# A change to a kernel

A Trainium2 kernel in raw Bass. Each change is traced through the code before it is run; then its result is given, and at the end why.

## The inputs

From the reference program:

~~~python
kernel_name = 'mk_prb_d2_jaxref_r8_999e2d'
~~~

The reference program's inputs, by name, type and shape:

~~~text
L0_attn_x: float32 [4, 512, 128]
L0_attn_Wq: float32 [128, 128]
L0_attn_Wk: float32 [128, 128]
L0_attn_Wv: float32 [128, 128]
L0_attn_Wo: float32 [128, 128]
L0_attn_bo: float32 [128]
L0_ffn_w_gate: int32 [384, 128]
L0_ffn_w_up: int32 [384, 128]
L0_ffn_w_down: int32 [128, 384]
L1_attn_w_qkv: float32 [3072, 128]
L1_attn_w_out: float32 [128, 1024]
L1_attn_b_out: float32 [128]
L1_ffn_g1: float32 [128]
L1_ffn_g2: float32 [128]
L1_ffn_w_down: float32 [128, 64]
L1_ffn_wq: float32 [64, 64]
L1_ffn_wk: float32 [64, 64]
L1_ffn_wv: float32 [64, 64]
L1_ffn_w_up: float32 [64, 128]
L1_ffn_router_w: float32 [128, 8]
L1_ffn_w1: float32 [8, 128, 256]
L1_ffn_w2: float32 [8, 256, 128]
L1_ffn_w3: float32 [8, 128, 256]
~~~

## The kernel

This version passes the check below. Parts that the changes do not touch are left out, as marked.

~~~python
from contextlib import ExitStack
import concourse.bass as bass
from concourse import mybir
import numpy as np
F32 = mybir.dt.float32
BF16 = mybir.dt.bfloat16
I32 = mybir.dt.int32
U32 = mybir.dt.uint32
ALU = mybir.AluOpType
ACT = mybir.ActivationFunctionType
AX = mybir.AxisListType
P = 128
BATCH, N, D = 4, 512, 128
T = N // P
H = 16
HD0, HD1, HDH = 8, 4, 64
HIDDEN = 384
FC0 = HIDDEN // P
EXPERTS, F = 8, 256
FC1 = F // P
BLOCK = 16
LEVELS = 4
LN_EPS, RMS_EPS, H_EPS = 1e-5, 1e-5, 1e-8
W_SCALE = 1.0 / 127.0
NEG = -1e30
R, C = 2, H // 2
G, GH = 4, 4
SLOT = 64
MROW = 48
Q_PARTS = (0, 1, 2, 0, 1, 0)
K_PARTS = (0, 0, 0, 1, 1, 2)
XT = T + 2
UNITS = G * XT // 2
SOFT = GH * T
P_RING = 6
L0_AT = 5
OT_AT = 6
MT_AT = 3
# ... lines 39 to 45 stand in the diff
def sharing(place):
    return [BANK + 2 * place, BANK + 2 * place + 1] if place < BANK else [(place - BANK) // 2]
ST_BANKS, O_T_BANKS, O_BANK = (0, 1, 2), ((3, 3), (3, 5)), 6
def smax_bank(a, n):
    early, late = (((0, 1, 2), (4, 5)), ((2, 3), ()))[a]
    banks = early if n < AHEAD[a] else late
    return banks[n % len(banks)]
def mt_bank(a, g):
    return (3 if g < 1 else 7, 3 if g < 2 else 7)[a]
SPREAD_BANK, HOUT_BANK = 7, 4
NORM0_AT = 34
ENDINGS = {1: ("asum",)}
for _t in range(T):
    ENDINGS.update({4 + 6 * _t: ("spread", _t, 0), 6 + 6 * _t: ("spread", _t, 1), 9 + 6 * _t: ("hout", _t)})
def pieces_at(u):
    g = u // 3 + 1
    if g >= G:
        return []
    return projections(g)[4 * (u % 3):4 * (u % 3 + 1)]
def projections(g):
    if g == 0:
        return [("hqk", 0, cc, side, 0) for cc in range(2) for side in range(2)] + \
            [("hv", 0, tp) for tp in range(T // 2)] + \
            [("hqk", 0, cc, side, 1) for cc in range(2) for side in range(2)] + [("hv", 0, XT // 2 - 1)]
    return [("hqk", g, cc, side, ext) for cc in range(2) for side in range(2) for ext in range(2)] + \
        [("hv", g, tp) for tp in range(XT // 2)]
def in_turn(pieces, steps):
    order = []
    for k in range(max(len(pieces), len(steps))):
        order += [("piece", p) for p in pieces[k:k + 1]] + [("step", n) for n in steps[k:k + 1]]
    return order
def maximum_beside(a, n):
    k = n - BESIDE_FROM[a] + AHEAD[a]
    return [k] if AHEAD[a] <= k < MAXIMA else []
def last_turn(a):
    return BESIDE_FROM[a] + MAXIMA - AHEAD[a] + MT_AT - 1
def maxima_at(u):
    if u < MAX1_FROM:
        return [], []
# ... lines 85 to 90 stand in the diff
    def output(e, tiles=range(T)):
        return [("output", e, t) for t in tiles]
# ... lines 93 to 99 stand in the diff
    pieces = both(4) + both(5)
    assert 2 * len(pieces) <= AHEAD[0]
    for k, piece in enumerate(pieces):
        places["max", 2 * k + 1] = [piece]
    places.update({
        "out0": hidden(6, 0) + output(5, (0, 1)), "norm1": hidden(6, 1) + output(5, (2, 3)),
        "xn1T": hidden(7, 0) + output(6, (0, 1)), "square": hidden(7, 1) + output(6, (2, 3)),
        "hT": output(7),
# ... lines 108 to 114 stand in the diff
    def begin(section):
        state.update(plan={}, uses=[0] * PLACES, signals=[0] * PLACES, order=[])
        plans[section] = (state["plan"], state["uses"], state["signals"])
    def use(place, *key, signalled=True):
        order = state["order"]
        since = order[len(order) - order[::-1].index(place):] if place in order else order
        shared = {o: state["uses"][o] for o in sharing(place) if o in since or place not in order}
        state["uses"][place] += 1
        state["signals"][place] += signalled
        order.append(place)
# ... lines 125 to 131 stand in the diff
        for item in BESIDE.get(place, []) if on else []:
            expert(*item)
    def maxima(a, n):
        g, i = divmod(n, SOFT)
        use(BANK + smax_bank(a, n), "smax", a, g, i)
        if g and i == MT_AT:
            use(BANK + mt_bank(a, g - 1), "mT", a, g - 1)
    def attention(a):
        for n in range(MAXIMA + LAG):
            g, i = divmod(n, SOFT)
            if g < G:
                use(BANK + ST_BANKS[n % len(ST_BANKS)], "st", a, g, i)
            if i == LAG and g < G:
                use(BANK + O_T_BANKS[a][g % 2], "oT", a, g, signalled=False)
            for k in maximum_beside(a, n):
                maxima(a, k)
            if n == last_turn(a):
                use(BANK + mt_bank(a, G - 1), "mT", a, G - 1)
            if g and i == OT_AT:
                use(BANK + O_BANK, "o", a, g - 1)
            if a == 1 and n in ENDINGS:
                ending(*ENDINGS[n])
        use(BANK + O_BANK, "o", a, G - 1)
    def ending(kind, *piece):
        if kind != "hout":
            use(BANK + SPREAD_BANK, kind, *piece)
        elif piece[0] == 0:
            use(BANK + HOUT_BANK, "hout")
    def junction(b, n):
        if n:
            use(BANK + 2, "xnT")
        if b:
            use(BANK + O_BANK, "aoT", 1)
        if n:
            use(0, "rope", 0)
        if b:
            use(BANK + 4, "up1")
        if n:
            use(BANK + 3, "v0")
            use(3, "rope", 1)
# ... lines 172 to 180 stand in the diff
        beside(on, "ffn")
        for n in range(AHEAD[0]):
            maxima(0, n)
            beside(on, ("max", n))
        attention(0)
        use(BANK + 0, "out0")
        use(BANK + O_BANK, "aoT", 0)
        beside(on, "out0")
        beside(on, "norm1")
# ... lines 190 to 198 stand in the diff
        for key in projections(0):
            use(3, *key)
        for u in range(UNITS + 2):
            if u < UNITS:
                use(0, "hs", u)
                early, late = maxima_at(u)
                for n in early:
                    maxima(1, n)
            if u >= 2 and (u - 2) % 3 == 0:
                use(2, "hy", (u - 2) // 3, signalled=False)
            if u < UNITS:
                for kind, key in in_turn(pieces_at(u), late):
                    if kind == "piece":
                        use(3, *key)
                    else:
                        maxima(1, key)
        attention(1)
    begin("first")
    junction(False, True)
    head(False)
    begin("body")
    rest()
    junction(True, True)
    head(True)
    begin("last")
    rest()
    junction(True, False)
    for item in EXPERT_ORDER:
        expert(*item)
    return plans
PLANS = product_plan()
class Batch:
    def __init__(self, section, reg, ahead):
        self.section, self.reg, self.ahead = section, reg, ahead
    def count(self, per_batch, k):
        k += per_batch * self.ahead
        return k if self.section != "body" else self.reg * per_batch + k
    def plan_count(self, kind, place, k):
        first, body = PLANS["first"][kind][place], PLANS["body"][kind][place]
        if self.section == "first":
            return k
        if self.section == "last":
            return first + (BATCH - 1) * body + k
        return self.reg * body + (first + k)
RINGS = {"hqk", "hv"}
def ring_before(plan):
    reader = {"hqk": "act", "hv": "act"}
    last, found = {}, {}
    for key, (pair, *_) in plan.items():
        before = last.get(pair)
        found[key] = before is not None and reader.get(key[0], 0) == reader.get(before[0], 1)
        last[pair] = key
    return found
LAST_KIND = {section: ring_before(plan[0]) for section, plan in PLANS.items()}
def build(nc, dram, out):
    ctx = ExitStack()
    with ctx:
# ... lines 256 to 264 left out
        w = {name: sb("w_" + name, shape) for name, shape in RESIDENT.items()}
# ... lines 266 to 269 left out
        hidden = sb("hidden", [P, 2, P], BF16)
# ... lines 271 to 276 left out
        hT = sb("hT", [P, N])
# ... lines 278 to 308 left out
        w_int = {name: wide[:, i, 0:HIDDEN].bitcast(I32) for i, name in enumerate(("gate", "up", "down"))}
# ... lines 310 to 318 left out
        logit = sb("logit", [P, T, EXPERTS])
# ... lines 320 to 353 left out
        esilu_done = sem("esilu_done", EXPERTS * FC1)
# ... lines 355 to 370 left out
        def fill(b, *key):
            place, _, signal, _ = PLANS[b.section][0][key]
            return filled[place][0], b.plan_count(2, place, signal + 1)
        def drain(b, *key):
            place, use, _, _ = PLANS[b.section][0][key]
            return drained[place][0], b.plan_count(1, place, use + 1)
        def room(b, *key):
            place, use, _, shared = PLANS[b.section][0][key]
            held = 2 if key[0] in RINGS and use > 1 and LAST_KIND[b.section][key] else 1
            return [(place, use - held)] + list(shared.items())
# ... lines 381 to 384 left out
        def bank(b, *key):
            place, use, _, _ = PLANS[b.section][0][key]
            if place >= BANK:
                return place - BANK
            return 2 * place + (use % 2 if key[0] in RINGS else 0)
# ... lines 390 to 405 left out
        def beside(moe, place, do):
            for item in BESIDE.get(place, []) if moe else []:
                do(moe, *item)
# ... lines 409 to 412 left out
        def _(sp):
            x_v = dram["x"].rearrange("b (t p) d -> b p t d", p=P)
            out_v = out.rearrange("b (t p) d -> b p t d", p=P)
            def stack(b, a):
# ... lines 417 to 427 left out
                for sides in ((0,), (1,)) if a == 0 else ((0, 1),):
                    for part, done in enumerate((hi_done, mid_done, lo_done)):
# ... lines 430 to 460 left out
            def head(b, moe):
                stacks(b, 0)
                rows(b, 0)
                if moe:
                    store(moe, drain(moe, "ey", EXPERTS - 1))
# ... lines 466 to 477 left out
        def _(pool):
# ... lines 479 to 482 left out
            pool.memset(hidden[:, :, :], 0.0).then_inc(setup_pool[0], 1)
            pool.wait_ge(setup_pool[0], 5)
            for k, sign in enumerate((-1, 1)):
                pool.affine_select(out=hidden[:, k, :], in_=hidden[:, k, :], compare_op=ALU.is_ge, fill=NEG,
# ... lines 487 to 501 left out
            def head(b, moe):
# ... lines 503 to 519 left out
                for level in range(1, LEVELS + 1):
# ... lines 521 to 523 left out
                    for kind, (odd, power) in enumerate(((1, level), (0, level), (0, 0))):
# ... lines 525 to 559 left out
        def _(act):
# ... lines 561 to 574 left out
            def split_rest(b, k, src, side):
                act.wait_ge(*nth(rem_done, b, k + 1))
                act.activation(parts[:, side, 1, :], src, ACT.Copy).then_inc(mid_done[0], 1)
            def attention(b, a):
                for g in range(G):
                    for i in range(SOFT):
                        n = (a * G + g) * SOFT + i
                        width = N - (i % T) * P
                        act.wait_ge(*fill(b, "st", a, g, i))
                        act.wait_ge(*nth(pv_done, b, max(n - P_RING + 1, 0)))
                        act.activation(probs[:, n % P_RING, 0:width], psum[:, bank(b, "st", a, g, i), 0:width],
                                       ACT.Exp, scale=(1.0 / HD0, 1.0 / HD1 ** 0.5)[a])\
                            .then_inc(*frees(b, "st", a, g, i))
                        if i == LAG and g:
                            output(b, a, g - 1)
                output(b, a, G - 1)
            def take_ao(b, a):
                act.wait_ge(*fill(b, "aoT", a))
                act.activation(aoT[:, :], psum[:, bank(b, "aoT", a), :], ACT.Copy).then_inc(*frees(b, "aoT", a))
            def output(b, a, g):
                act.wait_ge(*nth(pv_done, b, (a * G + g + 1) * SOFT))
                if g:
                    act.wait_ge(*fill(b, "o", a, g - 1))
                act.activation(o_sb[:, :], psum[:, bank(b, "oT", a, g), :], ACT.Copy).then_inc(*frees(b, "oT", a, g))
            def expert(b, kind, e, *piece):
                if kind == "output" or piece[1] == 0:
                    return
                fc = piece[0]
                act.wait_ge(*fill(b, "ehid", e, fc))
                if e:
                    act.wait_ge(*drain(b, "ehid", e - 1, fc))
                elif fc:
                    act.wait_ge(*nth(acc_done, b, 1))
                act.activation(esilu[fc], psum[:, bank(b, "ehid", e, fc), :], ACT.Silu)\
                    .then_inc(esilu_done[0], 1)
            def junction(b, after):
                if after:
                    act.wait_ge(*fill(after, "xnT"))
                    act.activation(xnT[:, :], psum[:, bank(after, "xnT"), :], ACT.Copy)\
                        .then_inc(*frees(after, "xnT"))
                if b:
                    take_ao(b, 1)
                if after:
                    act.wait_ge(*fill(after, "v0"))
                    act.activation(v_aug[:, :, :, 0:HD0],
                                   psum[:, bank(after, "v0"), :].rearrange("p (t h d) -> p t h d", t=T, h=H),
                                   ACT.Copy).then_inc(*frees(after, "v0"))
                    split(after, 0, rot[:, 0, :], 0)
                if b:
                    act.wait_ge(*fill(b, "tT"))
                    act.activation(hT[:, :], psum[:, bank(b, "tT"), :], ACT.Copy, scale=w["g2"][:, 0:1])\
# ... lines 626 to 638 stand in the diff
                    if f >= 2:
                        act.wait_ge(*drain(b, "ffn", f - 2))
                    act.activation(silu[f % 2], psum[:, bank(b, "ffn", f), :], ACT.Silu, scale=W_SCALE)\
                        .then_inc(silu_done[0], 1)
                beside(moe, "ffn", expert)
                for n in range(AHEAD[0]):
                    beside(moe, ("max", n), expert)
                attention(b, 0)
                take_ao(b, 0)
                beside(moe, "out0", expert)
                beside(moe, "norm1", expert)
                act.wait_ge(*fill(b, "xn1T"))
                act.activation(xn1T[:, :], psum[:, bank(b, "xn1T"), :], ACT.Copy).then_inc(*frees(b, "xn1T"))
                beside(moe, "xn1T", expert)
                beside(moe, "square", expert)
                act.wait_ge(in_rest[0], 16 * len(REST))
                act.wait_ge(*fill(b, "hT"))
                act.activation(h1T[:, :], psum[:, bank(b, "hT"), :], ACT.Copy, scale=w["g1"][:, 0:1])\
                    .then_inc(*frees(b, "hT"))
                beside(moe, "hT", expert)
                act.wait_ge(*fill(b, "c"))
                act.activation(cT[:, :], psum[0:64, bank(b, "c"), :], ACT.Copy).then_inc(*frees(b, "c"))
                act.wait_ge(*fill(b, "v1"))
                act.activation(v_aug[:, :, :, 0:HD1],
                               psum[:, bank(b, "v1"), 0:T * 64].rearrange("p (t h d) -> p t h d", t=T, h=H),
                               ACT.Copy).then_inc(*frees(b, "v1"))
            def rest(b, after):
                def take(key):
                    g = key[1]
                    act.wait_ge(*fill(b, *key))
                    if key == projections(g)[0] and g == 1:
                        act.wait_ge(*nth(lo_done, b, 3))
                    if key == projections(g)[0] and g >= 2:
                        act.wait_ge(*fill(b, "hs", 3 * (g - 1) - 1))
                    if key[0] == "hqk":
                        _, _, cc, side, ext = key
                        n0, n = (0, N) if ext == 0 else (N, 2 * P)
                        act.activation((qT, kT)[side][g % 2][:, cc, n0:n0 + n], psum[:, bank(b, *key), 0:n],
                                       ACT.Copy).then_inc(*frees(b, *key))
                        return
                    tp = key[2]
                    if tp == 0 and g >= 2:
                        act.wait_ge(*nth(hpv_done, b, 3 * (g - 1)))
                    act.activation(v_h[:, g % 2, 2 * tp:2 * tp + 2, :],
                                   psum[:, bank(b, *key), :].rearrange("p (t n) -> p t n", t=2),
                                   ACT.Copy).then_inc(*frees(b, *key))
                for k, key in enumerate(projections(0)):
                    take(key)
                    if k == 0:
                        split(b, 2, rot[:, 0, :], 0)
                    if k == 2:
# ... lines 690 to 702 left out
            def last(b):
                for item in EXPERT_ORDER:
                    expert(b, *item)
# ... lines 706 to 716 left out
        def router_start(dve, b):
            link, steps = chain(dve, b, 0)
            dve.wait_ge(*fill(b, "logit"))
            dve.tensor_copy(logit[:, :, :], psum[:, bank(b, "logit"), 0:T * EXPERTS].rearrange(
                "p (t e) -> p t e", t=T)).then_inc(*frees(b, "logit"))
            dve.wait_ge(*drain(b, "logit"))
            apart(dve, 4)
            for t in range(T):
                link(dve.max(top[:, t, :], logit[:, t, :]), wait=t == T - 1)
            link(dve.tensor_tensor(route[:, 0, :, :], logit[:, :, :], wide_of(top[:, :, 0]), ALU.subtract))
            assert steps[0] == ROUTE_SUB
        def router_end(dve, b):
            link, steps = chain(dve, b, ROUTE_SUB)
            apart(dve, 5)
            for t in range(T):
                link(dve.max_index(top_at[:, t, :], top[:, t, :], logit[:, t, :]), wait=t == T - 1)
            link(dve.tensor_copy(top_f[:, :, :], top_at[:, :, 0:2]))
            numbers = w["numbers"][:, :].unsqueeze(1).to_broadcast([P, T, EXPERTS])
            for k in range(2):
                link(dve.tensor_tensor(route[:, 2 + k, :, :], numbers, wide_of(top_f[:, :, k]), ALU.is_equal))
            link(dve.tensor_tensor(route[:, 2, :, :], route[:, 2, :, :], route[:, 3, :, :], ALU.add))
            dve.wait_ge(*nth(route_exp, b, 1))
            link(dve.tensor_reduce(route_s[:, 0, :], route[:, 1, :, :], AX.X, ALU.add))
            link(dve.reciprocal(route_s[:, 1, :], route_s[:, 0, :]))
            link(dve.tensor_tensor(route[:, 4, :, :], route[:, 1, :, :], wide_of(route_s[:, 1, :]), ALU.mult))
            link(dve.tensor_tensor(route[:, 4, :, :], route[:, 4, :, :], route[:, 2, :, :], ALU.mult))
            link(dve.tensor_reduce(route_s[:, 2, :], route[:, 4, :, :], AX.X, ALU.add))
            link(dve.reciprocal(route_s[:, 3, :], route_s[:, 2, :]))
            link(dve.tensor_tensor(route[:, 5, :, :], route[:, 4, :, :], wide_of(route_s[:, 3, :]), ALU.mult))
            assert steps[0] == ROUTE_STEPS, steps[0]
# ... lines 747 to 758 left out
        def _(dve):
            dve.memset(zeros[:, :], 0.0).then_inc(setup_dve[0], 1)
            dve.memset(ks[:, :, :], 1.0).then_inc(setup_dve[0], 1)
            for k, s in enumerate(primed):
# ... lines 763 to 863 left out
            def ending(b, kind, *piece):
                if kind == "asum":
                    dve.wait_ge(*fill(b, "asum"))
                    dve.scalar_tensor_tensor(
                        out=a_rc[:, 0, :, :], in0=psum[:, bank(b, "asum"), 0:T * H].rearrange(
                            "p (t h) -> p t h", t=T), scalar=H_EPS, in1=a_sum[:, 0:T, :],
                        op0=ALU.add, op1=ALU.add).then_inc(*frees(b, "asum"))
                    dve.wait_ge(*drain(b, "asum"))
                    dve.reciprocal(a_rc[:, 1, :, :], a_rc[:, 0, :, :]).then_inc(arc_done[0], 1)
                    dve.wait_ge(*nth(arc_done, b, 1))
                    widen(b, 0)
                    widen(b, 1)
                elif kind == "spread":
                    t, half = piece
                    y = wide[:, 4 * half:4 * half + 4, t * P:(t + 1) * P]
                    if t == 0 and half == 0:
                        dve.wait_ge(*drain(b, "hy", G - 1))
                    dve.wait_ge(*fill(b, "spread", t, half))
                    dve.tensor_tensor(y, psum[:, bank(b, "spread", t, half), :].rearrange("p (c n) -> p c n", c=4),
                                      y, ALU.mult).then_inc(*frees(b, "spread", t, half))
                    if half == 1 and t + 2 < T:
                        widen(b, t + 2)
                elif piece[0] == T - 1:
                    dve.wait_ge(*nth(base_done, b, 1))
                    dve.wait_ge(*fill(b, "hout"))
                    dve.tensor_tensor(x1[:, :, :], psum[:, bank(b, "hout"), :].rearrange("p (t d) -> p t d", t=T),
                                      x1[:, :, :], ALU.add).then_inc(*frees(b, "hout"))
            def expert(b, kind, e, *piece):
                if kind == "output":
                    if piece[0] == T - 1:
                        add_expert(dve, b, e)
                    return
                fc, k = piece
                if k == 0:
                    return
                dve.wait_ge(*nth(esilu_done, b, e * FC1 + fc + 1))
                dve.tensor_tensor(wide[:, 2 * (e % 2) + fc, :], psum[:, bank(b, "ehid", e, fc) + 1, :],
                                  esilu[fc], ALU.mult).then_inc(*frees(b, "ehid", e, fc))
            def junction(b, after):
                if not b:
                    stats0(after)
                    norm0(after)
                if b:
                    dve.wait_ge(*fill(b, "up1"))
                    dve.tensor_tensor(x2[:, :, :], psum[:, bank(b, "up1"), :].rearrange("p (t d) -> p t d", t=T),
                                      xn1[:, :, :], ALU.add).then_inc(*frees(b, "up1"))
                    dve.wait_ge(*drain(b, "up1"))
                    square_sums(b, 1, x2)
                if after:
                    rotate(after, 0, 0, "rope0", 0)
                if b:
                    rms_norm(b, 3, x2)
# ... lines 916 to 928 stand in the diff
                    dve.scalar_tensor_tensor(out=wide[:, L0_AT + f, :], in0=psum[:, bank(b, "ffn", f) + 1, :],
                                             scalar=W_SCALE * W_SCALE, in1=silu[f % 2],
                                             op0=ALU.mult, op1=ALU.mult).then_inc(*frees(b, "ffn", f))
                beside(moe, "ffn", expert)
                for n in range(AHEAD[0]):
                    maxima_step(b, 0, n)
                    beside(moe, ("max", n), expert)
                attention(b, 0, None)
                dve.wait_ge(*nth(xb_done, b, 1))
                dve.wait_ge(*fill(b, "out0"))
                dve.tensor_tensor(x_sb[:, :, :], psum[:, bank(b, "out0"), :].rearrange("p (t d) -> p t d", t=T),
                                  x_sb[:, :, :], ALU.add).then_inc(*frees(b, "out0"))
                dve.wait_ge(*drain(b, "out0"))
                norm_stats(b, 1, x_sb)
                beside(moe, "out0", expert)
                dve.wait_ge(*nth(rstd_done, b, 2))
                norm(b, 1, x_sb, xn1, xn1_done)
                beside(moe, "norm1", expert)
                dve.wait_ge(*nth(xn1_done, b, T))
                square_sums(b, 0, xn1)
                beside(moe, "xn1T", expert)
                rms_norm(b, 2, xn1)
                beside(moe, "square", expert)
                beside(moe, "hT", expert)
                rotate(b, 2, 0, "rope1", 0)
                split(b, 2, 0, 0)
            def rest(b, after):
                def extract(u):
                    kind = 0 if u % 3 < 2 else 1
                    pair = psum[:, bank(b, "hs", u):bank(b, "hs", u) + 2, :].rearrange("p k (h n) -> p (k h) n", n=P)
                    dve.wait_ge(*fill(b, "hs", u))
                    if u >= 2:
                        dve.wait_ge(*nth(hexp_done, b, u - 1))
                    for q in range(4):
                        rows = slice(32 * q, 32 * q + 32)
                        ins = dve.tensor_tensor(
                            s32[rows, u % 2, :, :], pair[rows, :, rows],
                            w["band"][rows, kind, :].unsqueeze(1).to_broadcast([32, 2 * GH, 32]), ALU.add)
                    ins.then_inc(*frees(b, "hs", u))
                    dve.wait_ge(*drain(b, "hs", u))
                    dve.tensor_reduce(hmx[:, u % 2, :], s32[:, u % 2, :, :], AX.X, ALU.max)\
                        .then_inc(hmax_done[0], 1)
                def turn(u):
                    g, tp = u // 3, u % 3
                    dve.wait_ge(*nth(hexp_done, b, u + 1))
                    dve.tensor_reduce(
                        a_sum[:, 2 * tp:2 * tp + 2, GH * g:GH * (g + 1)].rearrange("p t (c r) -> p r t c", r=R),
                        a32[:, u % 2, :, :].rearrange("p (r t c) n -> p r t c n", r=R, t=2), AX.X, ALU.add)\
                        .then_inc(hsum_done[0], 1)
                    if u >= 2:
                        dve.wait_ge(*nth(hpv_done, b, u - 1))
                    for q in range(4):
                        rows = slice(32 * q, 32 * q + 32)
                        ins = dve.transpose(a_bd[rows, u % 2, :, rows], a32[rows, u % 2, :, :])
                    ins.then_inc(habd_done[0], 1)
                for u in range(UNITS + 1):
                    early, late = maxima_at(u) if u < UNITS else ([], [])
                    for n in early:
                        maxima_step(b, 1, n)
                    if u < UNITS:
                        extract(u)
                    if u:
                        turn(u - 1)
                    for n in late:
# ... lines 993 to 1001 stand in the diff
        def _(pe):
            ident = w["ident"][:, :]
            used = {"first": [], "body": [], "last": []}
            seen = {}
            def product(b, *key):
                used[b.section].append(key)
                for place, n in room(b, *key):
                    if n > seen.get((b.section, place), -1):
                        pe.wait_ge(drained[place][0], b.plan_count(1, place, n + 1))
                        seen[b.section, place] = n
                return bank(b, *key)
            def turn4(b, key, src, ready, n0, parts_of=P):
                k = product(b, *key)
                for t in range(T):
                    if ready is not None:
                        pe.wait_ge(*nth(ready, b, n0 + t + 1))
                    ins = pe.transpose(psum[0:parts_of, k, t * P:(t + 1) * P], src[:, t, 0:parts_of], ident)
                ins.then_inc(*ends(b, *key))
            def scores_q(b, a, g, i):
                r, cc, t = i // (SOFT // R), i // T % (GH // R), i % T
                c = g * GH // R + cc
                k = product(b, "smax", a, g, i)
                pe.matmul(psum[:, k, 0:(t + 1) * P], qs[:, C * r + c, t * P:(t + 1) * P],
                          ks[:, c, 0:(t + 1) * P], start=True, stop=True)
                pe.matmul(psum[:, k, t * P:(t + 1) * P], ident_b[:, :], hidden[:, 0, :], start=False, stop=True,
                          skip_group_check=True).then_inc(*ends(b, "smax", a, g, i))
            def turn_maxima(b, a, g):
                k = product(b, "mT", a, g)
                pe.wait_ge(*drain(b, "smax", a, g, SOFT - 1))
                pe.transpose(psum[0:SOFT, k, 0:P], maxima[:, g % 2, :], ident).then_inc(*ends(b, "mT", a, g))
            def scores_k(b, a, g, i):
                j, kb = i // T, i % T
                h = g * GH + j
                k = product(b, "st", a, g, i)
                if i == 0:
                    pe.wait_ge(*nth(m_in[g], b, 16 * M_DMAS * (a + 1)))
                pe.matmul(psum[:, k, 0:N - kb * P], ks[:, h // R, kb * P:(kb + 1) * P],
                          qs[:, C * (h % R) + h // R, kb * P:N], start=True, stop=True)
                pe.matmul(psum[:, k, 0:P], ident_b[:, :], hidden[:, 1, :], start=False, stop=True,
                          skip_group_check=True).then_inc(*ends(b, "st", a, g, i))
            def weigh(b, a, g, i):
                j, kb = i // T, i % T
                n = (a * G + g) * SOFT + i
                k = bank(b, "oT", a, g)
                pe.wait_ge(*drain(b, "st", a, g, i))
                pe.matmul(psum[32 * j:32 * j + 32, k, kb * P:N], v_aug[:, kb, g * GH + j, :],
                          probs[:, n % P_RING, 0:N - kb * P], start=(kb == 0), stop=(kb == T - 1),
                          skip_group_check=True).then_inc(pv_done[0], 1)
            def turn_output(b, a, g):
                k = product(b, "o", a, g)
# ... lines 1052 to 1055 left out
            def ending(b, kind, *piece):
# ... lines 1057 to 1065 left out
                elif kind == "spread":
                    t, half = piece
# ... lines 1068 to 1074 left out
                else:
                    t = piece[0]
                    k = bank(b, "hout")
                    if t == 0:
                        product(b, "hout")
                    pe.wait_ge(*drain(b, "spread", t, 1))
                    for c in range(8):
                        ins = pe.matmul(psum[:, k, t * P:(t + 1) * P], wide[:, c, t * P:(t + 1) * P],
                                        w["out"][:, c, :], start=(t == 0 and c == 0), stop=(c == 7),
                                        skip_group_check=True)
                    if t == T - 1:
                        ins.then_inc(*ends(b, "hout"))
            def maxima_step(b, a, n):
                g, i = divmod(n, SOFT)
                if n == 0:
                    pe.wait_ge(*nth(stack_in[a], b, 16 * STACK_DMAS[a]))
                scores_q(b, a, g, i)
                if g and i == MT_AT:
                    turn_maxima(b, a, g - 1)
            def attention(b, a):
                for n in range(MAXIMA + LAG):
                    g, i = divmod(n, SOFT)
                    if g < G:
                        scores_k(b, a, g, i)
                    if i == LAG and g < G:
                        product(b, "oT", a, g)
                    if n >= LAG:
                        weigh(b, a, *divmod(n - LAG, SOFT))
                    for k in maximum_beside(a, n):
                        maxima_step(b, a, k)
                    if n == last_turn(a):
                        turn_maxima(b, a, G - 1)
                    if g and i == OT_AT:
                        turn_output(b, a, g - 1)
                    if a == 1 and n in ENDINGS:
                        ending(b, *ENDINGS[n])
                turn_output(b, a, G - 1)
            def turn_ao(b, a):
                k = product(b, "aoT", a)
                pe.wait_ge(*drain(b, "o", a, G - 1))
                for t in range(T):
                    ins = pe.transpose(psum[:, k, t * P:(t + 1) * P], ao[:, t, :], ident)
                ins.then_inc(*ends(b, "aoT", a))
            def expert(b, kind, e, *piece):
                if kind == "hidden":
                    fc, i = piece
                    k = bank(b, "ehid", e, fc)
                    if i == 0:
                        product(b, "ehid", e, fc)
                    ins = pe.matmul(psum[:, k + i, :], w[("w1", "w3")[i]][:, e, fc * P:(fc + 1) * P], hT[:, :],
                                    start=True, stop=True)
                    if i == 1:
                        ins.then_inc(*ends(b, "ehid", e, fc))
                    return
                t = piece[0]
# ... lines 1130 to 1136 stand in the diff
                                    wide[:, 2 * (e % 2) + fc, t * P:(t + 1) * P],
                                    w["w2"][:, e * FC1 + fc, :], start=(t == 0 and fc == 0),
                                    stop=(fc == FC1 - 1), skip_group_check=True)
                if t == T - 1:
                    ins.then_inc(*ends(b, "ey", e))
            pe.wait_ge(in_first[0], 16 * len(FIRST))
            pe.wait_ge(setup_pool[0], SETUP_POOL)
            pe.wait_ge(setup_dve[0], SETUP_DVE)
            def rope(b, k):
                bk = product(b, "rope", k)
                for swap in range(2):
                    ins = pe.matmul(psum[:, bk + swap, :], w["qk0"][:, 2 * k + swap, :], xnT[:, :],
                                    start=True, stop=True)
                ins.then_inc(*ends(b, "rope", k))
            def feed(b, f):
                bk = product(b, "ffn", f)
                for k, name in enumerate(("gate", "up")):
                    ins = pe.matmul(psum[:, bk + k, :], w_f[name][:, f * P:(f + 1) * P], xnT[:, :],
                                    start=True, stop=True)
                ins.then_inc(*ends(b, "ffn", f))
            def junction(b, after):
                if after:
                    turn4(after, ("xnT",), xn, xn_done, 0)
                if b:
                    turn_ao(b, 1)
                if after:
                    pe.wait_ge(*drain(after, "xnT"))
                    rope(after, 0)
                if b:
                    k = product(b, "up1")
                    pe.wait_ge(*drain(b, "aoT", 1))
                    for t in range(T):
                        ins = pe.matmul(psum[:, k, t * P:(t + 1) * P], aoT[0:64, t * P:(t + 1) * P],
                                        w["up1"][:, :], start=True, stop=True)
                    ins.then_inc(*ends(b, "up1"))
                if after:
                    k = product(after, "v0")
                    for t in range(T):
                        ins = pe.matmul(psum[:, k, t * P:(t + 1) * P], xnT[:, t * P:(t + 1) * P], w["v0"][:, :],
                                        start=True, stop=True)
                    ins.then_inc(*ends(after, "v0"))
                    rope(after, 1)
                    feed(after, 0)
                if b:
                    turn4(b, ("tT",), ao, h_done, T)
                    k = product(b, "logit")
                    pe.wait_ge(*drain(b, "tT"))
                    for t in range(T):
# ... lines 1185 to 1192 stand in the diff
                beside(moe, "ffn", expert)
                for n in range(AHEAD[0]):
                    maxima_step(b, 0, n)
                    beside(moe, ("max", n), expert)
                attention(b, 0)
                bk = product(b, "out0")
                pe.wait_ge(*drain(b, "ffn", FC0 - 1))
                for t in range(T):
                    for f in range(FC0):
                        pe.matmul(psum[:, bk, t * P:(t + 1) * P], wide[:, L0_AT + f, t * P:(t + 1) * P],
                                  w_f["down"][:, f * P:(f + 1) * P], start=(t == 0 and f == 0), stop=False,
                                  skip_group_check=True)
                turn_ao(b, 0)
                pe.wait_ge(*drain(b, "aoT", 0))
                for t in range(T):
                    ins = pe.matmul(psum[:, bk, t * P:(t + 1) * P], aoT[:, t * P:(t + 1) * P], w["o0"][:, :],
                                    start=False, stop=True, skip_group_check=True)
                ins.then_inc(*ends(b, "out0"))
                beside(moe, "out0", expert)
                beside(moe, "norm1", expert)
                pe.wait_ge(in_rest[0], 16 * len(REST))
                turn4(b, ("xn1T",), xn1, xn1_done, 0)
                beside(moe, "xn1T", expert)
                beside(moe, "square", expert)
                turn4(b, ("hT",), ao, h_done, 0)
                beside(moe, "hT", expert)
                bk = product(b, "c")
                pe.wait_ge(*drain(b, "hT"))
                pe.matmul(psum[0:64, bk, :], w["down1"][:, :], h1T[:, :], start=True, stop=True)\
                    .then_inc(*ends(b, "c"))
                bk = product(b, "rope", 2)
                pe.wait_ge(*drain(b, "c"))
                for swap in range(2):
                    ins = pe.matmul(psum[:, bk + swap, :], w["qk1"][:, swap, :], cT[:, :], start=True, stop=True)
                ins.then_inc(*ends(b, "rope", 2))
                bk = product(b, "v1")
                for t in range(T):
                    ins = pe.matmul(psum[:, bk, t * 64:(t + 1) * 64], cT[:, t * P:(t + 1) * P], w["v1"][:, :],
                                    start=True, stop=True)
                ins.then_inc(*ends(b, "v1"))
            def rest(b, after):
                def project(key):
                    k = product(b, *key)
                    g = key[1]
                    if key[0] == "hqk":
                        _, _, cc, side, ext = key
                        lhs = w["qkv"][:, side * H * HDH + (2 * g + cc) * P:][:, 0:P]
                        if g == 0 and ext == 1:
                            pe.wait_ge(*nth(coarse_done, b, COARSE_STEPS))
                        rhs, n = (xn1T[:, :], N) if ext == 0 else (coarse[:, side, :], 2 * P)
                        pe.matmul(psum[:, k, 0:n], lhs, rhs, start=True, stop=True).then_inc(*ends(b, *key))
# ... lines 1244 to 1302 left out
                for u in range(UNITS + 2):
# ... lines 1304 to 1308 left out
                    if u < UNITS:
                        for kind, key in in_turn(pieces_at(u), late):
                            if kind == "piece":
# ... lines 1312 to 1315 left out
            def last(b):
                for item in EXPERT_ORDER:
                    expert(b, *item)
            batches(pe, rest, junction, head, last)
            for section, keys in used.items():
# ... lines 1321 to 1329 left out
RESIDENT = {
# ... lines 1331 to 1334 left out
    "w1": [P, EXPERTS, F], "w3": [P, EXPERTS, F], "w2": [P, EXPERTS * FC1, P],
# ... lines 1336 to 1372 left out
def kernel(**inputs):
    import concourse.bacc as bacc
    from concourse.bass_utils import run_bass_kernel_spmd
    a = {k: np.asarray(v) for k, v in inputs.items()}
# ... lines 1377 to 1400 left out
    for name, v in arrays.items():
# ... lines 1402 to 1407 left out
~~~

## The check

Each version is built for the chip and then run in the instruction-level simulator with its race detector on. The run must end, and the outputs must be finite and agree with the reference within bounds. A version can fail by a data race, a semaphore race, a deadlock, NaN or inf, wrong values, a read of memory that it has not written, or a refusal by the build. The simulator fills memory that was never written with NaN and refuses most reads of bytes that still belong to an earlier tile.

## Change 1, to the kernel above

~~~diff
--- before.py
+++ after.py
@@ -39,7 +39,7 @@
 LAG = 3
 MAXIMA = G * SOFT
 AHEAD, BESIDE_FROM = (2 * SOFT, MAXIMA), (0, 0)
-MAX_FROM = 4
+MAX_FROM, MAX_TO = 4, 6
 LAST_SHARE = 1
 MAX1_FROM = 3
 BANK, PLACES = 4, 12
@@ -85,6 +85,8 @@
     share = [0] * MAX1_FROM + [2] * (UNITS - 3 - MAX1_FROM) + [LAST_SHARE] * 3
     lo, hi = [round(sum(share[:u + k]) * AHEAD[1] / sum(share)) for k in range(2)]
     return list(range(lo, (lo + hi) // 2)), list(range((lo + hi) // 2, hi))
+def two_pairs(e):
+    return e < MAX_FROM or e >= MAX_TO
 def beside_places():
     def hidden(e, fc):
         return [("hidden", e, fc, k) for k in range(2)]
@@ -93,7 +95,7 @@
     def both(e):
         return hidden(e, 0) + output(e - 1, (0, 1)) + hidden(e, 1) + output(e - 1, (2, 3))
     places = {
-        "start": hidden(0, 0) + hidden(0, 1),
+        "start0": hidden(0, 0), "start1": hidden(0, 1),
         "gate": hidden(1, 0) + output(0) + hidden(1, 1),
         "ffn": output(1) + hidden(2, 0) + hidden(2, 1) + both(3),
     }
@@ -108,7 +110,7 @@
     })
     return places
 BESIDE = beside_places()
-EXPERT_ORDER = [item for items in BESIDE.values() for item in items]
+EXPERT_ORDER = [item for place, items in BESIDE.items() if place not in ("start0", "start1") for item in items]
 def product_plan():
     plans = {}
     state = {}
@@ -125,7 +127,7 @@
         state["plan"][key] = (place, state["uses"][place], state["signals"][place], shared)
     def expert(kind, e, *piece):
         if kind == "hidden" and piece[1] == 0:
-            use(1 + piece[0] if e < MAX_FROM else 2, "ehid", e, piece[0])
+            use(1 + piece[0] if two_pairs(e) else 2, "ehid", e, piece[0])
         if kind == "output" and piece[0] == 0:
             use(BANK + 6 + e % 2, "ey", e)
     def beside(on, place):
@@ -172,9 +174,10 @@
             use(0, "ffn", 0)
         if b:
             use(BANK + 5, "tT")
-            use(BANK + 4, "logit")
+            use(BANK + 3, "logit")
+            beside(True, "start0")
+            beside(True, "start1")
     def head(on):
-        beside(on, "start")
         beside(on, "gate")
         for f in range(1, FC0):
             use((0, 3)[f % 2], "ffn", f)
@@ -190,9 +193,9 @@
         use(BANK + 1, "xn1T")
         beside(on, "xn1T")
         beside(on, "square")
-        use(BANK + 3, "hT")
+        use(BANK + 0, "hT")
         beside(on, "hT")
-        use(BANK + 0, "c")
+        use(BANK + 7, "c")
         use(1, "rope", 2)
         use(BANK + 1, "v1")
     def rest():
@@ -626,13 +629,15 @@
                         .then_inc(*frees(b, "tT"))
                 if after:
                     split_rest(after, 0, rot[:, 0, :], 0)
+                beside(b, "start0", expert)
+                if after:
                     split(after, 1, rot[:, 2, :], 1)
                     split_rest(after, 1, rot[:, 2, :], 1)
+                beside(b, "start1", expert)
                 if b:
                     act.wait_ge(*nth(route_done, b, ROUTE_SUB))
                     act.activation(route[:, 1, :, :], route[:, 0, :, :], ACT.Exp).then_inc(route_exp[0], 1)
             def head(b, moe):
-                beside(moe, "start", expert)
                 beside(moe, "gate", expert)
                 for f in range(FC0):
                     act.wait_ge(*fill(b, "ffn", f))
@@ -916,13 +921,15 @@
                 if after:
                     rotate(after, 1, 2, "rope0", 1)
                     split(after, 0, 0, 0)
+                beside(b, "start0", expert)
+                if after:
                     split(after, 1, 2, 1)
                 if b:
                     router_start(dve, b)
+                beside(b, "start1", expert)
+                if b:
+                    router_end(dve, b)
             def head(b, moe):
-                beside(moe, "start", expert)
-                if moe:
-                    router_end(dve, moe)
                 beside(moe, "gate", expert)
                 for f in range(FC0):
                     dve.wait_ge(*nth(silu_done, b, f + 1))
@@ -993,9 +1000,7 @@
                         maxima_step(b, 1, n)
                 attention(b, 1, after)
             def last(b):
-                for n, item in enumerate(EXPERT_ORDER):
-                    if n == len(BESIDE["start"]):
-                        router_end(dve, b)
+                for item in EXPERT_ORDER:
                     expert(b, *item)
             batches(dve, rest, junction, head, last)
         @block.tensor
@@ -1130,7 +1135,7 @@
                 k = bank(b, "ey", e)
                 if t == 0:
                     product(b, "ey", e)
-                    for fc in range(FC1 if e < MAX_FROM else 1):
+                    for fc in range(FC1 if two_pairs(e) else 1):
                         pe.wait_ge(*drain(b, "ehid", e, FC1 - 1 - fc))
                 for fc in range(FC1):
                     ins = pe.matmul(psum[:, k, t * P:(t + 1) * P],
@@ -1185,8 +1190,9 @@
                         ins = pe.matmul(psum[:, k, t * EXPERTS:(t + 1) * EXPERTS], hT[:, t * P:(t + 1) * P],
                                         w["router"][:, :], start=True, stop=True)
                     ins.then_inc(*ends(b, "logit"))
+                    beside(b, "start0", expert)
+                    beside(b, "start1", expert)
             def head(b, moe):
-                beside(moe, "start", expert)
                 beside(moe, "gate", expert)
                 for f in range(1, FC0):
                     feed(b, f)
~~~

### Trace

1. The diff, hunk by hunk.
- Constants: adds `MAX_TO = 6`. `two_pairs(e)` is true for e in 0..3 and 6..7.
- `places`: "start" splits into "start0" (`hidden(0, 0)`) and "start1" (`hidden(0, 1)`). `EXPERT_ORDER` leaves both out.
- Plan `expert`: "ehid" of experts 6 and 7 goes to pair 1 or 2 by fc, where it was always pair 2.
- Plan `junction`: "logit" moves from bank 4 to bank 3. The start pieces are planned in the junction.
- Plan `head`: "start" goes. "hT" moves from bank 3 to bank 0, and "c" from bank 0 to bank 7.
- ACT: start0 goes after `split_rest(after, 0, ...)`, start1 after side 1's splits and before the route Exp.
- DVE: start0 goes between `split(after, 0, 0, 0)` and `split(after, 1, 2, 1)`. `router_start`, start1 and `router_end` follow. `last` loses its `router_end` placement.
- PE: `ey` waits for both `ehid` drains when `two_pairs(e)`. The start pieces follow the logit products.

2. Plan bookkeeping. `sharing(place)` for pair 1 gives `[BANK + 2, BANK + 3]`, which is places 6 and 7, banks 2 and 3. For place 7 it gives `(7 - 4) // 2 = 1`, pair 1. `use` increments `state["uses"]` and then stores it, so the stored use is 1-based. `drain` waits for `use + 1`, so the drained semaphores start one high; the DVE loop `for k, s in enumerate(primed)` fits that. A shared entry holds `state["uses"][o]`, and `product` waits for `n + 1`, which means every use of o so far has been drained.

3. Experts 6 and 7 on two pairs. `ehid 6,0` takes banks 2 and 3 after attention 0, and `ehid 6,1` takes banks 4 and 5. Could a pair be overwritten while st, smax or mT data sits in bank 2 or 3? `shared` makes PE wait for places 6 and 7 as last used. For `ey`, `FC1 if two_pairs(e) else 1` gives two waits, fc 1 then fc 0, each on its own pair's semaphore. For e = 4 and 5 both pieces are on pair 2, so the fc 1 drain is the later count and covers fc 0. The esilu buffers are guarded by ACT's `act.wait_ge(*drain(b, "ehid", e - 1, fc))`, which looks up whichever place e - 1 used. Nothing fails here.

4. "hT" in bank 0. The previous user of bank 0 is "out0", whose drain is DVE's addition into `x_sb`, which precedes `norm_stats`. It is long done when PE reaches `turn4(b, ("hT",), ...)`. No cycle.

5. "c" in bank 7. Expert 7's `ey` uses `BANK + 6 + 7 % 2`, place 11, bank 7. PE runs `beside(moe, "hT", expert)` with `output(7)` and then `product(b, "c")`, which waits for the drain of `ey 7`. DVE's `beside(moe, "hT", expert)` calls `add_expert` for it before `rotate(b, 2, ...)`, and that rotation is what needs c. No cycle shows. The body of `add_expert` is left out.

6. "logit" in bank 3, place 7. With an `after`, v0 uses place 7 earlier in the same junction. ACT drains v0 in its junction before it takes tT. PE's product for logit waits for that drain, and ACT needs nothing of logit to get there. No cycle from this wait.

7. The start0 piece on PE, in section "body". The plan appends tT (place 9), logit (place 7), then `ehid 0,0` on place `1 + piece[0]` = 1, since `two_pairs(0)` is true. Is logit among its shared places? If place 1 has not appeared in `order`, `place not in order` takes both 6 and 7. If it has, `since` still contains place 7, because logit was appended immediately before. Either way `shared[7]` includes logit's use. Could `seen` skip the wait? `product(b, "logit")` recorded only the use before logit, from `use - held`. The shared count is one higher, so `n > seen` holds and PE emits a wait for logit's drain ahead of the matmul into banks 2 and 3.

8. Who drains logit? Only `router_start` on DVE: `dve.tensor_copy(logit[:, :, :], psum[:, bank(b, "logit"), ...]).then_inc(*frees(b, "logit"))`. Where does it stand on DVE's queue? The new junction reads:
 `split(after, 0, 0, 0)`
 `beside(b, "start0", expert)`
 `if after: split(after, 1, 2, 1)`
 `if b: router_start(dve, b)`
 So start0 comes first. `expert(b, "hidden", 0, 0, 0)` returns at k = 0. `expert(b, "hidden", 0, 0, 1)` issues `dve.wait_ge(*nth(esilu_done, b, 0 * FC1 + 0 + 1))`, the batch's first esilu.

9. Who raises that count? ACT's start0: `act.wait_ge(*fill(b, "ehid", 0, 0))`, then the Silu with `.then_inc(esilu_done[0], 1)`. The fill comes from PE's second matmul of `ehid 0,0`, through `ends(b, "ehid", 0, 0)`. Those matmuls stand behind PE's wait of step 7.
 The chain is therefore: PE waits for logit's drain; the drain is in DVE's `router_start`; DVE is stopped ahead of it on `esilu_done`; ACT is stopped on the fill of `ehid 0,0`; PE would make that fill. The cycle is closed. Each engine takes its instructions in program order, and the Trainium skill describes the Vector and Scalar queues as strict FIFO, so DVE cannot run the later copy past a waiting instruction.

10. Can an earlier count meet any of these waits? `esilu_done` is counted per batch, EXPERTS * FC1 = 16, and this batch's first increment is the one needed. For reg = 0 the wait is for 1, and nothing has raised it. Logit's drain is likewise an exact plan count on place 7, with v0's drain already counted as its own use. The lines defining `frees` and `ends` are left out, but their use fits `drain` and `fill`. In section "first", b is False, so the cycle is met at the first body junction. It would also stand in "last", where `after` is absent and start0 still precedes `router_start`.

11. Would the old placement have had this cycle? Logit was in bank 4 and the start pieces were in `head`, after `router_start` on DVE, so its copy was always issued before any `ehid` multiply.

12. The start1 piece. `ehid 0,1` on pair 2 (banks 4 and 5) waits for the tT drain by ACT. DVE has it after `router_start`, and ACT's route Exp follows it while DVE's `router_end` comes later, so this order would be consistent. ACT's extra wait `nth(acc_done, b, 1)` for fc 1 depends on an increment in unprinted lines and stays open.

13. Weighing. The cycle of steps 7 to 9 rests on printed lines, occurs on every schedule, and is met at the first junction that has a previous batch. No race or wrong value is found ahead of it, and the remaining bank moves are covered by plan waits. The forecast is a stop in the first body junction, with PE, ACT and DVE waiting on each other around `logit` and `ehid 0,0`.

Verdict before the run: it deadlocks (chance of passing: 3 in 100).

### Result

The version deadlocked.

~~~text
DeadlockException: Deadlock detected!
simulate(): machine quiescent with 16 timeline(s) still parked — deadlock:
  Core 0: ACT waits for PE, PE waits for ACT.
  The program has branches, so an instruction said to be still to come may never run.
  Core 0: ACT is stuck at I-1658 (Activation, kernel.py:611): filled_1 (Sem101) is 2 and must be >= 3. PE I-7067 (Matmult, kernel.py:1129) would add 1, but comes 1 instruction after I-7066, where PE is stuck; 12 more instructions would add to it.
  Core 0: PE is stuck at I-7066 (Matmult, kernel.py:1129): drained_7 (Sem119) is 44 and must be >= 45. ACT I-1287 (Activation, kernel.py:601) adds 1 on each pass of its loop, and ACT is stuck in that loop at I-1658; 79 more instructions would add to it.
  Core 0: PL is stuck at I-497 (TensorTensor, kernel.py:494): stats1_done (Sem132) is 8 and must be >= 16. DVE I-4172 (BNStats, kernel.py:777) would add 1, but comes 262 instructions after I-3651, where DVE is stuck; 7 more instructio
~~~

## Trying a fix

Steps 7 to 9 found it: PE lacks logit's drain (drained_7, 44 of 45) before `ehid 0,0`; ACT lacks that product's fill (filled_1, 2 of 3). `use(BANK + 3, "logit")` is the fault: bank 4 takes logit out of start0's pair and keeps the new order.

~~~diff
--- before.py
+++ after.py
@@ -175,5 +175,5 @@
         if b:
             use(BANK + 5, "tT")
-            use(BANK + 3, "logit")
+            use(BANK + 4, "logit")
             beside(True, "start0")
             beside(True, "start1")
~~~

With logit in bank 4, `ehid 0,0` in banks 2 and 3 needs no logit drain. `ehid 0,1` in banks 4 and 5 does, but `router_start` precedes start1 on DVE. Logit follows `up1` in bank 4, which DVE drains earlier. What remains is the earlier Silu's buffer `esilu`, whose layout and `acc_done` source are left out: a race hidden so far is possible, though a pass is likelier. Chance of passing: 77 in 100.

The patched version passed the check.

The pass confirms that logit's place in the banks of pair 1 closed the cycle. The patch cures it and keeps the start pieces in the junction, the two-pair experts and the moves of hT and c. It takes back the logit move and makes `ehid 0,1` wait for the logit copy. The forecast's doubt about left-out `esilu` and `acc_done` lines did not show in the simulator; the patched version was not run on a chip.

## Why change 1 failed

The rule comes from the kernel's own code: through `sharing(place)`, a product on a pair waits until every earlier product planned on one of its two banks alone is drained. Before the change, logit stood in bank 4 and DVE issued `router_start` in the junction, ahead of the start pieces in `head`. A chip would hang too, since these are real semaphore waits and the Trainium skill's pages describe the DVE and ACT queues as strict FIFO; this was not run.

The trace in hindsight. Steps 7 to 9 decided it and hold. Step 10 placed the stop at the first body junction, and the ACT count in the message fits that. The message names an ACT instruction as one that would add to drained_7, and its printed part does not show DVE's wait; that the missing drain is logit's follows from the printed plan, in which logit is the 44th use of place 7 and the count starts at one.

Step 10's "For reg = 0 the wait is for 1" and its use of `frees` and `ends` rest on left-out lines, as do step 5's `add_expert` and step 12's `acc_done`. The patched version keeps the hT and c banks, the two-pair experts and the start1 order, so in the simulator nothing that steps 3, 4, 5 and 12 looked at turned into a fault. Step 6 concerns logit in bank 3, which the patched version no longer has.

To carry over. When a product moves to another PSUM bank, list the pairs that share that bank and check that the moved product's drain stands, on the queue of the engine that does it, ahead of any wait that depends on the next product of such a pair. Do this especially when the same change also reorders work on the draining engine.
